# A change to a kernel

A Trainium2 kernel in raw Bass. Each change is traced through the code before it is run; then its result is given, and at the end why.

## The inputs

The reference program's inputs, by name, type and shape:

~~~text
x: float32 [625, 768]
src: int32 [10000]
dst: int32 [10000]
edge_type_4: int32 [10000]
L0_gnn_W1: float32 [4, 768, 768]
L0_gnn_root1: float32 [768, 768]
L0_gnn_b1: float32 [768]
L0_gnn_W2: float32 [4, 768, 768]
L0_gnn_root2: float32 [768, 768]
L0_gnn_b2: float32 [768]
L0_gnn_W3: float32 [4, 768, 768]
L0_gnn_root3: float32 [768, 768]
L0_gnn_b3: float32 [768]
L1_gnn_W1: float32 [768, 768]
L1_gnn_b1: float32 [768]
L1_gnn_W2: float32 [768, 768]
L1_gnn_b2: float32 [768]
L2_gnn_W1: float32 [768, 1024]
L2_gnn_a_src1: float32 [4, 256]
L2_gnn_a_dst1: float32 [4, 256]
L2_gnn_b1: float32 [1024]
L2_gnn_g1: float32 [1024]
L2_gnn_be1: float32 [1024]
L2_gnn_Wr1: float32 [768, 1024]
L2_gnn_br1: float32 [1024]
L2_gnn_W2: float32 [1024, 768]
L2_gnn_a_src2: float32 [1, 768]
L2_gnn_a_dst2: float32 [1, 768]
L2_gnn_b2: float32 [768]
L2_gnn_g2: float32 [768]
L2_gnn_be2: float32 [768]
L2_gnn_Wr2: float32 [1024, 768]
L2_gnn_br2: float32 [768]
L3_gnn_W1: float32 [768, 768]
L3_gnn_a_src1: float32 [8, 96]
L3_gnn_a_dst1: float32 [8, 96]
L3_gnn_b1: float32 [768]
L3_gnn_W2: float32 [768, 768]
L3_gnn_a_src2: float32 [1, 768]
L3_gnn_a_dst2: float32 [1, 768]
L3_gnn_b2: float32 [768]
~~~

## The kernel

This version passes the check below. Parts that the changes do not touch are left out, as marked.

~~~python
from contextlib import ExitStack
import concourse.bass as bass
from concourse import mybir
F32 = mybir.dt.float32
F32R = mybir.dt.float32r
BF16 = mybir.dt.bfloat16
FP16 = mybir.dt.float16
I32 = mybir.dt.int32
I16 = mybir.dt.int16
ALU = mybir.AluOpType
ACT = mybir.ActivationFunctionType
AX = mybir.AxisListType
N = 625
D = 768
E = 10000
BP = 125
NB = N // BP
KC = D // 128
HW = 384
# ... lines 20 to 32 left out
HID = 1024
HEADS2, C2 = 4, 256
HEADS3, C3 = 8, 96
WRING = 10
# ... lines 37 to 44 left out
K8 = HID // 128
# ... lines 46 to 61 left out
AHEAD = WRING - 1
class Attention:
    def __init__(self, before, heads, c, k, pieces, residual, chunk, loops, rows, turned, kept):
        g = before
        self.index = g.index + 1 if g else 0
        self.heads, self.c, self.k, self.pieces, self.residual, self.chunk = heads, c, k, pieces, residual, chunk
        self.loops = loops
        self.w = c + 1
        self.by_head = not residual and heads > 1
# ... lines 71 to 74 left out
        if heads == 1:
            self.units = [(HW, HW + 1), (0, HW)] * NB
        elif residual:
            self.units = [(h * self.w, self.w) for h, b in self.tiles]
        else:
            self.units = [(h * self.w, self.w) for h in range(heads)]
        self.gemm0 = g.gemm0 + len(g.banks) if g else 0
        self.head0 = g.head0 + g.heads if g else 0
# ... lines 83 to 89 stand in the diff
        self.turn_banks = [5, 6, 7] if residual else [4, 5, 6, 7]
        self.parts = []
# ... lines 92 to 95 left out
                else:
                    self.parts[-1][3] = c + 1
# ... lines 98 to 104 stand in the diff
        last = [j for j in range(i) if self.banks[j] == self.banks[i]]
        return self.gemm0 + last[-1] + 1 if last else 0
    def parts_of_tile(self, j):
        return self.part0 + max(i for i, p in enumerate(self.parts) if p[1] == j) + 1
    def parts_of_turn(self, v):
        return self.part0 + max(i for i, p in enumerate(self.parts) if p[0] == v) + 1
    def blocks_of_turn(self, v):
        return self.tile0 * NB + min(4 * (v + 1), len(self.tiles) * NB)
    def turns_within(self, tiles):
        return self.turns if tiles == len(self.tiles) else tiles * NB // 4
# ... lines 115 to 129 stand in the diff
PRE_RING = 4
SCORE_RANGES = ((0, 312), (311, N))
def score_chunks():
    return [(i, p, k) for i, q in enumerate(LAYERS) for p in range(len(q.pieces)) for k in range(q.k)]
# ... lines 134 to 137 left out
    for at in halves:
# ... lines 139 to 145 left out
class Memory:
    def __init__(self, nc):
        base = (nc.sbuf_base + 63) // 64 * 64
        def at(name, shape, dt, offset):
            return nc.alloc_sbuf_tensor_at(name, shape, dt, offset=base + offset)
# ... lines 151 to 162 left out
        bias = h + 6208
# ... lines 164 to 168 left out
        self.xh = at("xT_hi", [128, KC, NX], F32R, x)
        self.xl = at("xT_lo", [128, KC, NX], F32R, x + 15072)
# ... lines 171 to 221 left out
        self.before = at("strictly_before", [128, BP], BF16, tail + 3072)
# ... lines 223 to 246 left out
        self.feat = at("features", [128, 1028 * NB], F32, ah + 15360)
        self.resid = at("residual_product", [128, NB, HID], F32, ah + 35936)
        self.tiles = at("score_tiles", [128, 12, N], F32, ah + 56416)
# ... lines 250 to 254 left out
        self.par = [at("par0", [128, HID], F32, h), at("par1", [128, HID], F32, tail),
                    None, at("par3", [128, HID], F32, x + 40000)]
        self.dest0 = [at("dest_even", [128, HID], F32, ah + 56416 + 25024), self.par[3]]
        self.par0b = at("par0b", [128, D], F32, h + 3072)
        self.xh8 = at("x8T_hi", [128, K8, N], F32R, x)
        self.xl8 = at("x8T_lo", [128, K8, N], F32R, x + 20000)
# ... lines 261 to 275 left out
        self.pre_rows = at("score_a_rows", [128, 2, 2, HW], F32, ah + 15360)
        self.pre_out = at("score_products", [128, 2, HW], F32, ah + 15360 + 6144)
# ... lines 278 to 283 stand in the diff
    with ctx:
        nc.disable_value_cache = True
        mem = Memory(nc)
        ps = ctx.enter_context(nc.psum_tensor("psum", [128, 8 * 512], F32))
        def sem(name):
            return ctx.enter_context(nc.semaphore(name))
# ... lines 290 to 356 left out
        UNITS = 2 * NB
# ... lines 358 to 367 left out
        def bank(b, a=0, e=512, p=BP):
            return ps[0:p, b * 512 + a:b * 512 + e]
# ... lines 370 to 413 left out
        gemm_done = sem("gemm_done")
        gemm_read = sem("gemm_read")
        params_loaded = sem("params_loaded")
# ... lines 417 to 428 left out
        max_done = sem("max_done")
# ... lines 430 to 434 left out
        prob_used = sem("prob_used")
        part_done = sem("part_done")
        z_ready = sem("z_ready")
        part_read = sem("part_read")
        feat_biased = sem("feat_biased")
        rows_added = sem("rows_added")
        bias_added = sem("bias_added")
        mask_done = sem("mask_done")
        mask_read = sem("mask_read")
        layer_ready = sem("layer_ready")
        elu_in = sem("elu_in")
        elu_out = sem("elu_out")
        T_Q = [T_L1 + (1 + i) * UNITS for i in range(4)]
        def score_pieces(off):
            a = off
# ... lines 450 to 472 left out
        def strip(h):
            return mem.resid[0:BP, :, h * C3:(h + 1) * C3]
        def unit_bank(q, u):
            a, width = q.units[u]
            return bank(q.out_bank(u), 0, width)
# ... lines 478 to 483 stand in the diff
        def feat_flat(q, m, a, e):
            v = mem.feat[0:BP, 0:NB * q.heads * q.w].rearrange("p (m n) -> p m n", m=NB)
            return v[:, m, a:e]
        def features_of(q, piece):
            a, width = piece
            h, out = a // q.c, []
            while h * q.c < a + width:
                p, e = max(a, h * q.c), min(a + width, (h + 1) * q.c)
                out.append((h, p - h * q.c, e - h * q.c, p - a))
                h += 1
            return out
# ... lines 495 to 540 left out
        def _(pool):
# ... lines 542 to 545 left out
            nc.gpsimd.memset(mem.before[:, :], 1.0).then_inc(consts_ready, 1)
# ... lines 547 to 609 left out
            lo_split = [ACT_SPLITS]
# ... lines 611 to 679 stand in the diff
        @block.scalar
        def _(act):
            def turn_hi(u0, k, dst_hi, func, m, banks=RING_BANKS):
                for i in range(2):
                    act.wait_ge(turned, u0 + (2 * m + i + 1))
                    u = unit(k, m, i)
                    nc.scalar.activation(unit_out(dst_hi, u), unit_in(turn_bank(2 * m + i, banks), u), func
                                         ).then_inc(xT_hi_ready, 1)
            def read_sweep(s):
# ... lines 689 to 693 left out
                nc.scalar.activation(mem.packed[0:BP, 4, 512:NC], bank(6, 0, TAIL), ACT.Copy).then_inc(sweep_read, 1)
                for m in range(NB):
                    nc.scalar.activation(mem.packed[0:BP, m, 0:512], bank(m), ACT.Copy).then_inc(sweep_read, 1)
            def read_odd(s, m):
# ... lines 698 to 709 left out
                nc.scalar.activation(o, t, ACT.Copy, bias=-SNAP).then_inc(odd_ready, 1)
# ... lines 711 to 751 left out
            def counts_cast(r, m):
                act.wait_ge(decoded, (2 + r // 2) * PER_SWEEP + m + 1)
                p = span(m)
                nc.scalar.activation(mem.adj[r][0:p, m, :], mem.cnt[0:p, r, m, :], ACT.Copy).then_inc(adj_ready, 1)
            for m in range(NB):
                counts_cast(0, m)
            for i in range(H_LAYER):
# ... lines 759 to 764 left out
                if i == NB - 1:
                    nc.scalar.activation(mem.ctot[0:BP, :, :], mem.cnt[0:BP, 0, :, 0:N], ACT.Copy).then_inc(ctot_begun, 1)
# ... lines 767 to 770 left out
            def load_chunk(c):
# ... lines 772 to 774 left out
                if k == 0:
# ... lines 776 to 779 left out
                    for side in range(2):
                        act.dma_start(mem.pre_rows[:, n % 2, side, 0:width],
                                      vec[A_ROWS[i][side]][a:a + width].rearrange("(a n) -> a n", a=1)
                                      .to_broadcast([128, width])).then_inc(pre_rows_loaded[n % 2], 16)
# ... lines 784 to 833 left out
            def load_row(name, row, width):
                act.dma_start(row[0:BP, 0:width],
                              vec[name].rearrange("(a n) -> a n", a=1).to_broadcast([BP, width])
                              ).then_inc(params_loaded, 16)
            chunks_split = [ACT_SPLITS]
            def split_hi(end):
                for c in range(chunks_split[0], min(end, NCHUNKS)):
                    act.wait_ge(raw_loaded[c % RAW], 16 * (c // RAW + 1))
                    act.wait_ge(w_used, c - WRING + 1)
                    nc.scalar.activation(mem.wh[:, c % WRING, :], mem.raw[:, c % RAW, :], ACT.Copy
                                         ).then_inc(w_hi_ready, 1)
                chunks_split[0] = max(chunks_split[0], min(end, NCHUNKS))
            def keep_row(q, h):
                act.wait_ge(row_sent, q.head0 + h + 1)
                if h >= 4:
                    act.wait_ge(g_ready, q.tile0 + (h - 3) * NB)
                a = row_col(q)
                nc.scalar.activation(kept_row(q, h), ps[0:BP, a:a + N], ACT.Copy, scale=1.0 - SLOPE).then_inc(row_kept, 1)
            exps_made = {q.index: 0 for q in LAYERS}
            def exps(q, tiles):
                for v in range(exps_made[q.index], q.turns_within(tiles)):
                    act.wait_ge(g_turned, q.blocks_of_turn(v))
                    last = min(4 * v + 4, len(q.tiles) * NB)
                    for n in range(4 * v, last):
                        h, b = q.tiles[n // NB]
                        t = turned_part(q, v, n, n + 1)
                        ins = nc.scalar.activation(t, t, ACT.Exp, bias=mem.al_src2[0:BP, n % NB, h:h + 1])
                    ins.then_inc(exp_done, 1)
# ... lines 862 to 871 stand in the diff
                            c = 1 if b else 0
                            nc.scalar.activation(mem.al_T[0:2 * q.heads, a + c:e], bank(6 + b, c, e - a, 2 * q.heads), ACT.Copy
                                                 ).then_inc(al_copied, 1)
# ... lines 875 to 883 stand in the diff
                        for h, p, e, off in features_of(q, (a, width)):
                            ins = nc.scalar.activation(feat_flat(q, m, h * q.w + p, h * q.w + e),
                                                       b[:, off:off + e - p], ACT.Copy)
                    ins.then_inc(gemm_read, 1)
                    if g == NB - 1:
                        act.wait_ge(al_turned, q.index + 1)
                        nc.scalar.activation(mem.al[0:BP, :, 0:2 * q.heads],
# ... lines 891 to 900 stand in the diff
                width = q.c if q.index == 0 else HW
                if q.index == 0:
# ... lines 903 to 906 left out
                nc.scalar.activation(dest, bank(q.out_bank(u), 0, width), ACT.Copy, scale=z).then_inc(part_read, 1)
            def turn_hi_unit(u0, k, dst_hi, n, banks):
                act.wait_ge(turned, u0 + n + 1)
                u = unit(k, n // 2, n % 2)
                nc.scalar.activation(unit_out(dst_hi, u), unit_in(turn_bank(n, banks), u), ACT.Copy).then_inc(xT_hi_ready, 1)
            par = mem.par
            act.wait_ge(out_done, OUT_L1 + 4 * NB)
            act.wait_ge(sums_moved, 1)
            for args in (("L2_gnn_b1", par[0], HID), ("L2_gnn_g1", par[1], HID)):
# ... lines 916 to 940 stand in the diff
                if j % 4 == 1 and 0 <= b < NB:
                    norm(2, dest0, dest0)(b)
                n = (j - 9) // 4
                if j % 4 in (1, 2) and 0 <= n < NB:
                    turn_hi_unit(T_Q[1], K8, mem.xh8, 2 * n + j % 4 - 1, X8_BANKS)
            act.wait_ge(layer_ready, NB)
            for args in (("L2_gnn_b2", par[1], D), ("L2_gnn_br2", par[3], D),
                         ("L2_gnn_g2", par[0], D), ("L2_gnn_be2", mem.par0b, D)):
                load_row(*args)
            split_hi(Q0.end + AHEAD)
# ... lines 951 to 962 stand in the diff
                if 0 <= s - 1 < NB:
                    std(4)(s - 1)
                    norm(4, x_res, x_res)(s - 1)
                if s < NB:
# ... lines 967 to 973 stand in the diff
            def elu_exp(h):
                act.wait_ge(elu_in, h + 1)
                if h >= 2:
                    act.wait_ge(layer_ready, NB + h - 1)
# ... lines 978 to 998 left out
        def _(dve):
# ... lines 1000 to 1265 left out
            def score_weights(c):
# ... lines 1267 to 1273 left out
                if i == 2:
                    h0, heads = a // q.c, width // q.c
# ... lines 1276 to 1289 left out
                else:
                    last = None
                    for side in range(2):
                        for h, u, v, off in features_of(q, (a, width)):
                            out = mem.sums[i][:, k, side, h:h + 1] if u == 0 else mem.pre_part[:, k, side:side + 1]
                            last = weight_sum(raw[:, off:off + v - u], mem.pre_rows[:, n % 2, side, off:off + v - u], out)
# ... lines 1296 to 1406 left out
            def masks(n):
# ... lines 1408 to 1412 left out
                row = bank(7, 0, e - a)
# ... lines 1414 to 1456 left out
            def scores_begin(q):
                v = mem.feat[0:BP, 0:NB * q.heads * q.w].rearrange("p (h w) -> p h w", w=q.w)
                link(nc.vector.memset(v[:, :, q.c:q.w], 1.0))
                dve.wait_ge(al_ready, q.index + 1)
# ... lines 1461 to 1464 left out
            def largest(q, h, m):
# ... lines 1466 to 1468 left out
                done = (q.head0 + h) * NB + m
                if done:
                    dve.wait_ge(max_done, done)
# ... lines 1472 to 1475 left out
                ).then_inc(max_done, 1)
            def columns(q, h):
                dve.wait_ge(max_done, (q.head0 + h + 1) * NB)
# ... lines 1479 to 1485 left out
            def probs(q, tiles):
                cnt = mem.cnt_loop if q.loops else mem.ctot
                end = [i for i, part in enumerate(q.parts) if part[0] < q.turns_within(tiles)][-1] + 1
                for v, j, c0, c1 in q.parts[parts_made[q.index]:end]:
# ... lines 1490 to 1492 left out
                    if i >= 0 and c0 == 0:
                        if not q.by_head:
                            dve.wait_ge(part_done, q.unit0 + i + 1)
                        elif i % NB == NB - 1:
                            dve.wait_ge(part_done, q.unit0 + i // NB + 1)
# ... lines 1498 to 1508 left out
            def lo_unit(u0, k, dst_hi, dst_lo, n, banks):
                dve.wait_ge(xT_hi_ready, u0 + n + 1)
                u = unit(k, n // 2, n % 2)
                nc.vector.tensor_tensor(unit_out(dst_lo, u), unit_in(turn_bank(n, banks), u), unit_out(dst_hi, u).bitcast(F32),
                                        ALU.subtract).then_inc(xT_lo_ready, 1)
            def q0_stat(b, f):
                dve.wait_ge(part_read, 4 * b + 2 * f + 2)
                return stat(b, f, dest0(b)[:, f * 512:(f + 1) * 512])
# ... lines 1517 to 1525 stand in the diff
                dve.wait_ge(cols_ready, q.head0 + h + 1)
                dve.wait_ge(row_kept, q.head0 + h + 1)
# ... lines 1528 to 1531 left out
            scores_begin(Q0)
# ... lines 1533 to 1539 left out
            for j in range(4 * NB + 7):
                if j + 3 < 4 * NB:
                    steep_or_flat(Q0, j + 3)
                if j < 4 * NB:
                    h, b = Q0.tiles[j]
                    dve.wait_ge(part_done, j + 1)
                    inverse(mem.z[0:BP, b, h:h + 1], bank(Q0.out_bank(j), C2, C2 + 1), False).then_inc(z_ready, 1)
# ... lines 1547 to 1555 left out
                if j % 4 == 1 and 0 <= b < NB:
                    shift(2)(b)
                b = (j - 7) // 4
                if j % 4 == 3 and 0 <= b < NB:
                    q0_out(b)
                n = (j - 9) // 4
                if j % 4 in (1, 2) and 0 <= n < NB:
                    lo_unit(T_Q[1], K8, mem.xh8, mem.xl8, 2 * n + j % 4 - 1, X8_BANKS)
            def q1_stat(b, half):
                dve.wait_ge(part_read, Q1.unit0 + 2 * b + half + 1)
                a = 0 if half else HW
                return stat(b, 1 - half, x_res(b, a, a + HW))
            def q1_out(b):
                t = x_res(b)
                dve.wait_ge(gained, NB + b + 1)
                link(nc.vector.tensor_tensor(t, t, mem.resid[0:BP, b, 0:D], ALU.add))
                stat(b, 0, x_res(b, 0, HW))
                link(stat(b, 1, x_res(b, HW, D)))
# ... lines 1574 to 1581 left out
            for s in range(NB + 2):
                if s < NB:
                    dve.wait_ge(part_done, Q1.unit0 + 2 * s + 1)
                    inverse(mem.z[0:BP, s, 0:1], bank(Q1.out_bank(2 * s), HW, HW + 1), False).then_inc(z_ready, 1)
# ... lines 1586 to 1595 left out
            def head_read(h):
                dve.wait_ge(part_done, Q2.unit0 + h + 1)
# ... lines 1598 to 1600 left out
                nc.vector.tensor_tensor(t, head_out(h)[:, :, 0:C3], mem.z[0:BP, :, h % 2:h % 2 + 1].to_broadcast([BP, NB, C3]),
                                        ALU.mult).then_inc(part_read, 1)
                dve.wait_ge(part_read, Q2.unit0 + h + 1)
                b = mem.par[1][0:BP, h * C3:(h + 1) * C3].rearrange("p (a c) -> p a c", a=1).to_broadcast([BP, NB, C3])
                nc.vector.tensor_tensor(t, t, b, ALU.add).then_inc(elu_in, 1)
            def head_elu(h):
                dve.wait_ge(elu_out, h + 1)
                e, t = mem.elu[0:BP, h % 2, :, :], strip(h)
# ... lines 1609 to 1615 stand in the diff
                columns(Q2, h)
# ... lines 1617 to 1637 left out
            def last_half(b, half):
                dve.wait_ge(part_done, Q3.unit0 + 2 * b + half + 1)
# ... lines 1640 to 1644 left out
                dve.sem_inc(part_read, 1)
# ... lines 1646 to 1653 left out
            for s in range(NB):
                dve.wait_ge(part_done, Q3.unit0 + 2 * s + 1)
# ... lines 1656 to 1663 left out
        def _(pe):
# ... lines 1665 to 1677 left out
            def gemm_block(o, xh, xl, m, k, c, static, width, stop, owed=False, cols=nodes):
                for j in range(k):
                    if m == 0:
                        pe.wait_ge(w_lo_ready, c + (j + 1))
                    slot = (static + j) % WRING
                    h, l, wh, wl = xh[:, j, cols(m)], xl[:, j, cols(m)], mem.wh[:, slot, 0:width], mem.wl[:, slot, 0:width]
                    ins = nc.tensor.matmul(o, h, wl, start=(j == 0), stop=False, skip_group_check=True)
                    if owed and j == 0:
                        ins.then_inc(w_used, 1)
                    nc.tensor.matmul(o, l, wh, start=False, stop=False, skip_group_check=True)
                    ins = nc.tensor.matmul(o, h, wh, start=False, stop=stop and j == k - 1, skip_group_check=True)
                    if m == NB - 1 and j < k - 1:
                        ins.then_inc(w_used, 1)
                return ins
# ... lines 1692 to 1831 left out
            def product(l, f, i):
# ... lines 1833 to 1840 left out
                gemm_block(bank(ring_bank(u), 0, HW, span(s)), mem.xh, mem.xl, s, KC, l * L0_CHUNKS + k0, k0, HW, True,
                           owed=(i == 0 and l + f != 1), cols=nodes_x).then_inc(h_done, 1)
# ... lines 1843 to 1892 left out
            def gcn_product(layer, f, s):
# ... lines 1894 to 1905 left out
                gemm_block(bank(ring_bank(n), 0, HW, span(s)), mem.xh, mem.xl, s, KC, c, c, HW, True,
                           owed=(layer == 0 and n == 0), cols=nodes_x).then_inc(h_done, 1)
# ... lines 1908 to 1947 left out
                    agg1(layer, f, NB - 1, False)
# ... lines 1949 to 1958 stand in the diff
                n = len(q.pieces)
                c = q.chunk + piece * q.k + j
                slot, width = c % WRING, q.pieces[piece % n][1]
                pe.wait_ge(w_lo_ready, c + 1)
                wh, wl = mem.wh[:, slot, 0:width], mem.wl[:, slot, 0:width]
                for m in range(NB):
# ... lines 1965 to 1971 stand in the diff
                    if owed[0]:
                        ins.then_inc(w_used, 1)
                        owed[0] = False
                    nc.tensor.matmul(o, l, wh, start=False, stop=False, skip_group_check=True)
                    ins = nc.tensor.matmul(o, h, wh, start=False, stop=(j == q.k - 1), skip_group_check=True)
                    if j == q.k - 1:
                        ins.then_inc(gemm_done, 1)
                    elif m == NB - 1:
# ... lines 1980 to 1985 stand in the diff
                w = 2 * q.heads
                for b, (a, e) in enumerate(SCORE_RANGES):
                    for j in range(q.k):
                        o = bank(6 + b, 0, e - a, w)
                        wa_h, wa_l = mem.wa_hi[:, j * w:(j + 1) * w], mem.wa_lo[:, j * w:(j + 1) * w]
                        nc.tensor.matmul(o, wa_l, xh[:, j, a:e], start=(j == 0), stop=False, skip_group_check=True)
                        nc.tensor.matmul(o, wa_h, xl[:, j, a:e], start=False, stop=False, skip_group_check=True)
# ... lines 1993 to 1995 left out
            def turn_scores(q):
                pe.wait_ge(al_copied, 2 * (q.index + 1))
                w = 2 * q.heads
# ... lines 1999 to 2001 left out
                owed[0] = True
# ... lines 2003 to 2009 stand in the diff
                for p, e, a, z in score_pieces(row_col(q)):
                    ins = nc.tensor.matmul(ps[0:BP, p:e], mem.ident[0:w, h:h + 1].to_broadcast([w, BP]),
                                           mem.al_T[0:w, a:z], start=True, stop=True)
                ins.then_inc(row_sent, 1)
            def turn_tile(q, j):
                pe.wait_ge(g_ready, q.tile0 + j + 1)
                ring = len(q.turn_banks)
                for c in range(NB):
                    n = j * NB + c
                    v = n // 4
                    if n % 4 == 0:
                        if v >= ring:
                            pe.wait_ge(prob_ready, q.parts_of_turn(v - ring))
                        elif q.residual:
                            pe.wait_ge(max_done, (q.head0 + q.heads) * NB)
                        else:
                            pe.wait_ge(gemm_read, q.gemm0 + q.turn_banks[v] + 1)
                    nc.tensor.transpose(turned_part(q, v, n, n + 1), g_tile(q, j)[:, nodes(c)], mem.ident[0:BP, 0:BP]
                                        ).then_inc(g_turned, 1)
            def sum_unit(q, j, u):
                h, b = q.tiles[j]
                a, width = q.units[u]
                off = b * q.w if q.by_head else 0
                if u >= q.out_banks and not off:
                    pe.wait_ge(part_read, q.unit0 + u - q.out_banks + 1)
                for k in range(NB):
                    ins = nc.tensor.matmul(bank(q.out_bank(u), off, off + width), blocks(p_tile(q, j))[:, k, :],
                                           feat_flat(q, k, a, a + width), start=(k == 0 and off == 0),
                                           stop=(k == NB - 1), skip_group_check=True)
                    if owed[0]:
                        ins.then_inc(w_used, 1)
                        owed[0] = False
                return ins
            def sum_tile(q, j, between=None):
# ... lines 2044 to 2050 stand in the diff
                    sum_unit(q, j, 2 * j).then_inc(part_done, 1)
                    if between is not None:
                        between()
                    sum_unit(q, j, 2 * j + 1).then_inc(part_done, 1)
                elif q.by_head:
                    sum_unit(q, j, h).then_inc(part_done if b == NB - 1 else prob_used, 1)
# ... lines 2057 to 2063 stand in the diff
                        turn_tile(q, q.turned_at[step])
                    chunk_step(q, xh, xl, 1 + step // q.k, step % q.k)
            def turn_unit(column, u0, n, k, banks):
                used = [p for p in range(n) if turn_bank(p, banks) == turn_bank(n, banks)]
# ... lines 2068 to 2073 left out
            def q0_begin(m):
                if m == NB - 1:
                    early_scores(Q0, mem.xh, mem.xl, T_Q[0])
                first_piece(Q0, mem.xh, mem.xl, T_Q[0], m)
            in_steps((turn_normed(1, T_Q[0]), 0), (q0_begin, 2))
            turn_scores(Q0)
# ... lines 2080 to 2090 stand in the diff
            def q1_first(m):
                first_piece(Q1, mem.xh8, mem.xl8, T_Q[1], m)
            q1_first(0)
            turn_x8(6)
            turn_x8(7)
            q1_first(1)
            q1_first(2)
            turn_x8(8)
            turn_x8(9)
# ... lines 2100 to 2102 left out
            turn_scores(Q1)
            chunks_and_scores(Q1, mem.xh8, mem.xl8)
            def turn_x2(m):
                if m == 0:
                    pe.wait_ge(prob_ready, Q1.parts_of_tile(NB - 1))
# ... lines 2108 to 2114 stand in the diff
            q2_first(1)
            turn_x2(4)
            q2_first(2)
            q2_first(3)
            early_scores(Q2, mem.xh, mem.xl, T_Q[2])
# ... lines 2120 to 2131 left out
            def turn_q2(m):
                pe.wait_ge(layer_ready, NB + HEADS3)
# ... lines 2134 to 2150 left out
    for w, pieces in mats:
        for a, width in pieces:
# ... lines 2153 to 2165 left out
        for piece in PIECES:
# ... lines 2167 to 2201 left out
~~~

## The check

Each version is built for the chip and then run in the instruction-level simulator with its race detector on. The run must end, and the outputs must be finite and agree with the reference within bounds. A version can fail by a data race, a semaphore race, a deadlock, NaN or inf, wrong values, a read of memory that it has not written, or a refusal by the build. The simulator fills memory that was never written with NaN and refuses most reads of bytes that still belong to an earlier tile.

## Change 1, to the kernel above

~~~diff
--- before.py
+++ after.py
@@ -83,7 +83,10 @@
         self.tile0 = g.tile0 + len(g.tiles) if g else 0
         self.unit0 = g.unit0 + len(g.units) if g else 0
         n = len(pieces)
-        self.banks = [b % 8 for b in range(NB * n)] + (list(range(NB)) * n if residual else [])
+        if residual:
+            self.banks = list(range(NB)) * n + [4 if i % 2 and (i < 10 or heads == 1) else 3 for i in range(NB * n)]
+        else:
+            self.banks = [b % 8 for b in range(NB * n)]
         self.end = chunk + (2 if residual else 1) * n * k
         self.rows_at, self.turned_at, self.kept_after = rows, turned, kept
         self.row_bank = 5 if residual else 2
@@ -98,7 +101,7 @@
         self.turns = self.parts[-1][0] + 1
         self.part0 = g.part0 + len(g.parts) if g else 0
         self.turn0 = g.turn0 + g.turns if g else 0
-        self.out_banks = 2 if self.by_head else 4
+        self.out_banks = 2 if self.by_head else 3 if residual else 4
         self.p_ring = {0: 4, 1: 5, 2: 6, 3: 5}[self.index]
         self.g_ring = {0: 2, 1: 3, 2: 3, 3: 3}[self.index]
     def free_count(self, i):
@@ -115,15 +118,14 @@
     def out_bank(self, u):
         return u % self.out_banks
 Q0 = Attention(None, HEADS2, C2, KC, PIECES1, True, BASE_L2, True,
-               {13: (0,), 16: (1,), 19: (2,), 22: (3,)}, {26: 0, 27: 1, 28: 2},
-               {2: ((0, 1), 0), 3: ((2, 3), 0), 4: ((), 3)})
+               {1: (0,), 4: (1,), 7: (2,), 10: (3,)}, {},
+               {0: ((1, (0,), 0), (4, (1,), 0)), 1: ((7, (2,), 0), (10, (3,), 0))})
 Q1 = Attention(Q0, 1, D, K8, PIECES, True, BASE_L2B, True,
-               {9: (0,)}, {13: 0, 14: 1, 15: 2, 17: 3, 18: 4},
-               {1: ((0,), 3), 2: ((), NB)})
+               {1: (0,)}, {4: 0, 5: 1, 6: 2, 7: 3}, {0: ((1, (0,), 0), (5, (), 2), (7, (), 4))})
 Q2 = Attention(Q1, HEADS3, C3, KC, PIECES, False, BASE_L3, False,
-               {1: (0,), 4: (1,)}, {}, {0: ((0, 1), 0)})
+               {1: (0,), 4: (1,)}, {}, {0: ((1, (0,), 0), (4, (1,), 0))})
 Q3 = Attention(Q2, 1, D, KC, PIECES, False, BASE_L3 + 2 * KC, False,
-               {1: (0,)}, {}, {0: ((0,), 0)})
+               {1: (0,)}, {}, {0: ((1, (0,), 0),)})
 LAYERS = (Q0, Q1, Q2, Q3)
 A_ROWS = (("L2_gnn_a_src1", "L2_gnn_a_dst1"), ("L2_gnn_a_src2", "L2_gnn_a_dst2"),
           ("L3_gnn_a_src1", "L3_gnn_a_dst1"), ("L3_gnn_a_src2", "L3_gnn_a_dst2"))
@@ -278,6 +280,7 @@
         self.pre_part = at("score_parts", [128, K8, 2], F32, ah + 15360 + 9216)
         self.z = at("z", [128, NB, 4], F32, cols + 160 * 7)
         self.shift = at("ln_shift", [128, NB], F32, cols + 160 * 7 + 96)
+        self.br1 = [at("br1_first", [128, HW], F32, h + 4096), at("br1_rest", [128, HID - HW], F32, bias + 6272)]
         self.max_scratch = at("max_scratch", [128, N], F32, bias + 6272)
 def program(nc, x, src, dst, etype, weights, rgcn_bias, gcn_bias, vec, out):
     ctx = ExitStack()
@@ -478,6 +481,9 @@
         def dest0(b):
             return mem.dest0[b % 2][0:BP, :]
         X8_BANKS = [4] * 6 + [5, 6, 7, 4]
+        Q0_BESIDE = {0: (4,), 1: (5,), 2: (6,), 3: (7,), 4: (8,), 5: (9,), 6: (10,), 10: (11,), 13: (12,), 15: (13,), 16: (14,)}
+        def br1_row(a, width):
+            return mem.br1[0][0:BP, a:a + width] if a < HW else mem.br1[1][0:BP, a - HW:a - HW + width]
         def feat(q, m, h0=0, h1=None):
             v = mem.feat[0:BP, 0:NB * q.heads * q.w].rearrange("p (m h w) -> p m h w", m=NB, h=q.heads)
             return v[:, m, h0:q.heads if h1 is None else h1, 0:q.c]
@@ -611,69 +617,84 @@
             def split_to(end):
                 split_lo(lo_split[0], max(lo_split[0], end))
                 lo_split[0] = max(lo_split[0], end)
-            def feature_bias(q, row, m):
-                pool.wait_ge(gemm_read, q.gemm0 + NB * len(q.pieces))
-                f = feat(q, m)
-                b = row[0:BP, 0:q.heads * q.c].rearrange("p (h c) -> p h c", h=q.heads)
-                nc.gpsimd.tensor_tensor(f, f, b, ALU.add).then_inc(feat_biased, 1)
+            def q0_feature_bias(p):
+                pool.wait_ge(gemm_read, Q0.gemm0 + NB * (p + 1))
+                f = mem.feat[0:BP, 0:NB * Q0.heads * Q0.w].rearrange("p (m n) -> p m n", m=NB)
+                for h, u, v, off in features_of(Q0, Q0.pieces[p]):
+                    t = f[:, :, h * Q0.w + u:h * Q0.w + v]
+                    b = mem.par[0][0:BP, h * C2 + u:h * C2 + v].rearrange("p (a c) -> p a c", a=1).to_broadcast([BP, NB, v - u])
+                    nc.gpsimd.tensor_tensor(t, t, b, ALU.add).then_inc(feat_biased, 1)
+            def q1_feature_bias(m):
+                pool.wait_ge(gemm_read, Q1.gemm0 + NB * len(Q1.pieces))
+                f = feat_flat(Q1, m, 0, D)
+                nc.gpsimd.tensor_tensor(f, f, mem.par[1][0:BP, 0:D], ALU.add).then_inc(feat_biased, 1)
             def q0_gain(b):
                 pool.wait_ge(normed[2], b + 1)
                 nc.gpsimd.tensor_tensor(dest0(b), dest0(b), mem.par[1][0:BP, :], ALU.mult).then_inc(gained, 1)
-            def q0_residual(p):
-                a, width = Q0.pieces[p]
-                pool.wait_ge(gemm_read, Q0.gemm0 + NB * (len(Q0.pieces) + p + 1))
-                r = mem.resid[0:BP, :, a:a + width]
-                b = mem.par[3][0:BP, a:a + width].rearrange("p (a c) -> p a c", a=1).to_broadcast([BP, NB, width])
-                nc.gpsimd.tensor_tensor(r, r, b, ALU.add).then_inc(bias_added, 1)
+            def q0_residual(i):
+                (a, width), m = Q0.pieces[i // NB], i % NB
+                pool.wait_ge(gemm_read, Q0.gemm0 + NB * len(Q0.pieces) + i + 1)
+                if i == NB:
+                    pool.wait_ge(params_loaded, 16 * 4)
+                r = mem.resid[0:BP, m, a:a + width]
+                nc.gpsimd.tensor_tensor(r, r, br1_row(a, width), ALU.add).then_inc(bias_added, 1)
+            split_to(Q0.chunk + 12)
+            pool.wait_ge(params_loaded, 16 * 3)
+            q0_feature_bias(0)
+            split_to(Q0.chunk + 18)
+            q0_feature_bias(1)
             split_to(Q0.chunk + 26)
-            pool.wait_ge(params_loaded, 16 * 3)
-            for m in range(NB):
-                feature_bias(Q0, mem.par[0], m)
-                split_to(Q0.chunk + 27 + m)
-            split_to(Q0.chunk + 32)
-            q0_residual(0)
-            split_to(Q0.end)
-            for j in range(len(Q0.tiles)):
-                split_to(min(Q0.end + 2 + 2 * max(0, j - 3), Q0.end + AHEAD))
-                if j in (3, 7):
-                    q0_residual(j // 4 + 1)
-                if j >= 11 and (j - 11) % 4 == 0:
-                    q0_gain((j - 11) // 4)
-            for b in range(3, NB):
-                q0_gain(b)
+            q0_feature_bias(2)
+            for i in range(NB * len(Q0.pieces)):
+                if i == 10:
+                    q0_gain(0)
+                elif i == 11:
+                    q0_gain(1)
+                elif i == 12:
+                    q0_gain(2)
+                q0_residual(i)
+                if i == 4:
+                    split_to(Q0.chunk + 32)
+                elif i == 9:
+                    split_to(Q0.end + 2)
+            split_to(Q0.end + 8)
+            q0_gain(3)
+            split_to(Q0.end + AHEAD)
+            q0_gain(4)
             def skip_row(m):
                 x = mem.xres[0:BP, m, :]
                 nc.gpsimd.tensor_tensor(x, x, mem.par[3][0:BP, 0:D], ALU.add).then_inc(rows_added, 1)
             def q1_residual(m):
                 r = mem.resid[0:BP, m, 0:D]
+                pool.wait_ge(gemm_read, Q1.gemm0 + NB * (len(Q1.pieces) + 1) + m + 1)
                 nc.gpsimd.tensor_tensor(r, r, mem.xres[0:BP, m, :], ALU.add).then_inc(bias_added, 1)
             def q1_gain(b):
                 pool.wait_ge(normed[3], b + 1)
                 nc.gpsimd.tensor_tensor(mem.xres[0:BP, b, :], mem.xres[0:BP, b, :], mem.par[0][0:BP, 0:D], ALU.mult
                                         ).then_inc(gained, 1)
-            split_to(Q1.chunk + 18)
-            pool.wait_ge(params_loaded, 16 * 8)
+            split_to(Q1.chunk + 11)
+            pool.wait_ge(params_loaded, 16 * 9)
             nc.gpsimd.tensor_tensor(mem.par[3][0:BP, 0:D], mem.par[3][0:BP, 0:D], mem.par0b[0:BP, :], ALU.add
                                     ).then_inc(rows_added, 1)
             pool.wait_ge(rows_added, 1)
             for m in range(NB):
+                split_to(Q1.chunk + 12 + m)
                 skip_row(m)
-                split_to(Q1.chunk + 19 + m)
-            for j in range(len(Q1.tiles)):
-                split_to(Q1.chunk + 24 + max(0, j - 1))
-                feature_bias(Q1, mem.par[1], j)
-            split_to(Q1.end + 5)
-            pool.wait_ge(gemm_read, Q1.gemm0 + len(Q1.banks))
+            split_to(Q1.chunk + 25)
+            for m in range(NB):
+                q1_feature_bias(m)
+            split_to(Q1.end)
             pool.wait_ge(rows_added, 1 + NB)
-            for m in range(NB):
-                q1_residual(m)
             for b in range(NB):
-                q1_gain(b)
-                split_to(Q1.end + 5 + b)
+                q1_residual(b)
+                if b:
+                    q1_gain(b - 1)
+            split_to(Q1.end + 7)
+            q1_gain(NB - 1)
             split_to(Q2.chunk + 15)
             split_to(Q2.end + AHEAD)
             split_to(NCHUNKS)
-            pool.wait_ge(params_loaded, 16 * 10)
+            pool.wait_ge(params_loaded, 16 * 11)
             for m in range(NB):
                 r = mem.xres[0:BP, m, :]
                 nc.gpsimd.tensor_tensor(r, r, mem.par[1][0:BP, 0:D], ALU.add).then_inc(res_biased, 1)
@@ -862,10 +883,10 @@
                 exps_made[q.index] = max(exps_made[q.index], q.turns_within(tiles))
             def feature_product(q):
                 n = len(q.pieces)
-                for g, bank_ in enumerate(q.banks):
+                for g, bank_ in enumerate(q.banks[0:NB * n]):
                     piece, m = g // NB, g % NB
                     if m == (NB - 1 if piece == 0 else 0):
-                        split_hi(q.chunk + (piece + 1) * q.k + (8 if piece >= n - 1 else 4))
+                        split_hi(q.chunk + (piece + 1) * q.k + 8)
                     if g == NB - 1:
                         act.wait_ge(al_summed, q.index + 1)
                         for b, (a, e) in enumerate(SCORE_RANGES):
@@ -875,9 +896,7 @@
                     act.wait_ge(gemm_done, q.gemm0 + g + 1)
                     a, width = q.pieces[piece % n]
                     b = bank(bank_, 0, width)
-                    if piece >= n:
-                        ins = nc.scalar.activation(mem.resid[0:BP, m, a:a + width], b, ACT.Copy)
-                    elif a % q.c == 0 and width % q.c == 0:
+                    if a % q.c == 0 and width % q.c == 0:
                         ins = nc.scalar.activation(feat(q, m, a // q.c, (a + width) // q.c),
                                                    b.rearrange("p (h c) -> p h c", c=q.c), ACT.Copy)
                     else:
@@ -891,10 +910,21 @@
                                              bank(7, 0, NB * 16).rearrange("p (m h) -> p m h", m=NB)[:, :, 0:2 * q.heads],
                                              ACT.Copy).then_inc(al_ready, 1)
                     if m == NB - 1 and piece in q.kept_after:
-                        heads, tiles = q.kept_after[piece]
-                        for h in heads:
-                            keep_row(q, h)
-                        exps(q, tiles)
+                        for step, heads, tiles in q.kept_after[piece]:
+                            split_hi(q.chunk + q.k + step + 7)
+                            for h in heads:
+                                keep_row(q, h)
+                            exps(q, tiles)
+            def residual_read(q, i):
+                n = len(q.pieces)
+                p, m = i // NB, i % NB
+                if m == NB - 1:
+                    split_hi(q.chunk + (n + p + 1) * q.k + 7)
+                a, width = q.pieces[p]
+                g = NB * n + i
+                act.wait_ge(gemm_done, q.gemm0 + g + 1)
+                nc.scalar.activation(mem.resid[0:BP, m, a:a + width], bank(q.banks[g], 0, width), ACT.Copy
+                                     ).then_inc(gemm_read, 1)
             def out_scaled(q, u, dest):
                 act.wait_ge(z_ready, (u if q.index == 0 else len(Q0.units) + u // 2) + 1)
                 act.wait_ge(part_done, q.unit0 + u + 1)
@@ -916,25 +946,35 @@
                 load_row(*args)
             in_steps((std(1), 0), (norm(1, x_nat, x_res), 1), (hi(T_Q[0], KC, mem.xh), 2))
             act.wait_ge(counts_kept, 1)
-            load_row("L2_gnn_br1", par[3], HID)
+            def load_part(name, row, a, width):
+                act.dma_start(row[0:BP, 0:width],
+                              vec[name][a:a + width].rearrange("(a n) -> a n", a=1).to_broadcast([BP, width])
+                              ).then_inc(params_loaded, 16)
+            load_part("L2_gnn_br1", mem.br1[0], 0, HW)
             feature_product(Q0)
-            act.wait_ge(feat_biased, NB)
+            split_hi(Q0.chunk + 26)
+            act.wait_ge(max_done, HEADS2 * NB)
+            load_part("L2_gnn_br1", mem.br1[1], HW, HID - HW)
+            residual_read(Q0, 0)
+            exps(Q0, 2)
+            residual_read(Q0, 1)
+            exps(Q0, 3)
+            residual_read(Q0, 2)
+            residual_read(Q0, 3)
+            act.wait_ge(feat_biased, 5)
             load_row("L2_gnn_be1", par[0], HID)
             def q0_read(j):
                 h, b = Q0.tiles[j]
-                if h == 0:
-                    if b == 1:
-                        act.wait_ge(bias_added, 3)
-                    if b >= 2:
-                        act.wait_ge(layer_ready, b - 1)
+                if h == 0 and b >= 2:
+                    act.wait_ge(layer_ready, b - 1)
                 out_scaled(Q0, j, dest0(b)[:, h * C2:(h + 1) * C2])
             for j in range(4 * NB + 7):
                 if j < 4 * NB:
                     q0_read(j)
                 if j + 4 <= 4 * NB:
                     exps(Q0, j + 4)
-                if j < 4:
-                    split_hi(Q0.end + 2 * j + 3)
+                for i in Q0_BESIDE.get(j, ()):
+                    residual_read(Q0, i)
                 b = (j - 4) // 4
                 if j % 4 == 0 and 0 <= b < NB:
                     std(2)(b)
@@ -951,12 +991,16 @@
             feature_product(Q1)
             def q1_read(b, half):
                 if half == 0:
-                    act.wait_ge(bias_added, 3 + b + 1)
+                    act.wait_ge(bias_added, 15 + b + 1)
                 a = 0 if half else HW
                 out_scaled(Q1, 2 * b + half, mem.xres[0:BP, b, a:a + HW])
-            split_hi(Q1.end + 5)
+            split_hi(Q1.chunk + 25)
+            exps(Q1, NB)
+            for i in range(NB):
+                residual_read(Q1, i)
             for s in range(NB + 2):
                 if s < NB:
+                    residual_read(Q1, NB + s)
                     q1_read(s, 0)
                 if 0 <= s - 2 < NB:
                     turn_hi(T_Q[2], KC, mem.xh, ACT.Copy, s - 2)
@@ -967,7 +1011,6 @@
                     q1_read(s, 1)
                     std(3)(s)
                     norm(3, x_res, x_res)(s)
-                    split_hi(Q1.end + 6 + s)
             load_row("L3_gnn_b1", par[1], D)
             split_hi(Q1.end + AHEAD)
             feature_product(Q2)
@@ -1517,9 +1560,9 @@
             def q0_out(b):
                 t, r = dest0(b), mem.resid[0:BP, b, :]
                 dve.wait_ge(gained, b + 1)
-                dve.wait_ge(params_loaded, 16 * 4)
+                dve.wait_ge(params_loaded, 16 * 5)
                 link(nc.vector.tensor_tensor(t, t, mem.par[0][0:BP, :], ALU.add))
-                dve.wait_ge(bias_added, 3)
+                dve.wait_ge(bias_added, 11 + b)
                 nc.vector.scalar_tensor_tensor(r, t, 0.0, r, ALU.max, ALU.add).then_inc(layer_ready, 1)
             def steep_or_flat(q, j):
                 h, b = q.tiles[j]
@@ -1609,7 +1652,7 @@
                 link(nc.vector.tensor_scalar(e, e, 1.0, -1.0, ALU.min, ALU.add))
                 nc.vector.scalar_tensor_tensor(t, t, 0.0, e, ALU.max, ALU.add).then_inc(layer_ready, 1)
             scores_begin(Q2)
-            dve.wait_ge(params_loaded, 16 * 9)
+            dve.wait_ge(params_loaded, 16 * 10)
             for h in range(2):
                 for m in range(NB):
                     largest(Q2, h, m)
@@ -1949,10 +1992,13 @@
             owed = [False]
             def first_piece(q, xh, xl, u0, m):
                 pe.wait_ge(xT_lo_ready, u0 + 2 * (m + 1))
-                if q.index in (1, 2) and m < 4:
+                if q.index in (1, 2):
                     before = LAYERS[q.index - 1]
-                    last = max(u for u in range(len(before.units)) if before.out_bank(u) == m)
-                    pe.wait_ge(part_read, before.unit0 + last + 1)
+                    if m < before.out_banks:
+                        last = max(u for u in range(len(before.units)) if before.out_bank(u) == m)
+                        pe.wait_ge(part_read, before.unit0 + last + 1)
+                    else:
+                        pe.wait_ge(gemm_read, before.gemm0 + len(before.banks))
                 gemm_block(bank(q.banks[m], 0, q.pieces[0][1]), xh, xl, m, q.k, q.chunk, q.chunk,
                            q.pieces[0][1], True).then_inc(gemm_done, 1)
             def chunk_step(q, xh, xl, piece, j):
@@ -1965,7 +2011,7 @@
                     g = piece * NB + m
                     if j == 0 and q.free_count(g):
                         pe.wait_ge(gemm_read, q.free_count(g))
-                    if j == 0 and piece == 1 and q.banks[g] == 7:
+                    if j == 0 and piece == 1 and q.banks[g] == 7 and not q.residual:
                         pe.wait_ge(al_ready, q.index + 1)
                     o, h, l = bank(q.banks[g], 0, width), xh[:, j, nodes(m)], xl[:, j, nodes(m)]
                     ins = nc.tensor.matmul(o, h, wl, start=(j == 0), stop=False, skip_group_check=True)
@@ -1980,6 +2026,13 @@
                         ins.then_inc(w_used, 1)
                 if j == q.k - 1:
                     owed[0] = True
+            def residual_unit(q, xh, xl, i):
+                n = len(q.pieces)
+                p, m = i // NB, i % NB
+                g, c, width = NB * n + i, q.chunk + (n + p) * q.k, q.pieces[p][1]
+                pe.wait_ge(gemm_read, q.free_count(g))
+                gemm_block(bank(q.banks[g], 0, width), xh, xl, m, q.k, c, c, width, True, owed=owed[0]).then_inc(gemm_done, 1)
+                owed[0] = m == NB - 1
             def early_scores(q, xh, xl, u0):
                 pe.wait_ge(xT_lo_ready, u0 + 2 * NB)
                 pe.wait_ge(wa_ready, q.index + 1)
@@ -2003,7 +2056,8 @@
             def send_row(q, h):
                 if h == 0:
                     pe.wait_ge(al_ready, q.index + 1)
-                    pe.wait_ge(gemm_read, q.gemm0 + NB * (len(q.pieces) if q.residual else 1))
+                    if not q.residual:
+                        pe.wait_ge(gemm_read, q.gemm0 + NB)
                 else:
                     pe.wait_ge(max_done, (q.head0 + h) * NB)
                 w = 2 * q.heads
@@ -2044,7 +2098,7 @@
                 pe.wait_ge(prob_ready, q.parts_of_tile(j))
                 h, b = q.tiles[j]
                 if j == 0:
-                    pe.wait_ge(gemm_read, q.gemm0 + len(q.banks))
+                    pe.wait_ge(gemm_read, q.gemm0 + NB * len(q.pieces))
                     if q.loops:
                         pe.wait_ge(feat_biased, NB * (q.index + 1))
                 if q.heads == 1:
@@ -2057,7 +2111,7 @@
                 else:
                     sum_unit(q, j, j).then_inc(part_done, 1)
             def chunks_and_scores(q, xh, xl):
-                for step in range((len(q.banks) // NB - 1) * q.k):
+                for step in range((len(q.pieces) - 1) * q.k):
                     for h in q.rows_at.get(step, ()):
                         send_row(q, h)
                     if step in q.turned_at:
@@ -2080,11 +2134,19 @@
             chunks_and_scores(Q0, mem.xh, mem.xl)
             def turn_x8(n):
                 pe.wait_ge(layer_ready, n // 2 + 1)
+                if n == 0:
+                    pe.wait_ge(gemm_read, Q0.gemm0 + NB * len(Q0.pieces) + 10)
                 turn_unit(of(mem.resid), T_Q[1], n, K8, X8_BANKS)
+            for i, tiles in ((0, (0, 1)), (1, (2,)), (2, ()), (3, ())):
+                residual_unit(Q0, mem.xh, mem.xl, i)
+                for j in tiles:
+                    turn_tile(Q0, j)
             for j in range(4 * NB):
                 sum_tile(Q0, j)
                 if j + 3 < 4 * NB:
                     turn_tile(Q0, j + 3)
+                for i in Q0_BESIDE.get(j, ()):
+                    residual_unit(Q0, mem.xh, mem.xl, i)
                 n = (j - 8) // 4
                 if j >= 8 and j % 4 < 2:
                     turn_x8(2 * n + j % 4)
@@ -2108,7 +2170,11 @@
                 turn_normed(4, T_Q[2])(m)
             def q2_first(m):
                 first_piece(Q2, mem.xh, mem.xl, T_Q[2], m)
+            turn_tile(Q1, NB - 1)
+            for i in range(NB):
+                residual_unit(Q1, mem.xh8, mem.xl8, i)
             for b in range(NB):
+                residual_unit(Q1, mem.xh8, mem.xl8, NB + b)
                 sum_tile(Q1, b, (lambda: turn_x2(b - 2)) if b >= 2 else None)
             turn_x2(3)
             q2_first(0)
~~~

### Trace

1. The hunks, in order.
- Attention: residual `banks` get a tail of 3/4, `out_banks` becomes 3, and the `rows_at`, `turned_at` and `kept_after` tables move earlier.
- Memory: `br1` in two parts, at h+4096 (1536 B) and at bias+6272 (2560 B).
- Helpers: `Q0_BESIDE`, `br1_row`.
- Pool: feature bias per piece, residual bias per unit, a new order of `split_to` and gains, `params_loaded` counts raised by one.
- Act: `feature_product` stops before the residual pieces; new `residual_read`; `split_hi` calls moved; br1 loaded by two DMAs.
- DVE: `params_loaded` 5 and 10, `bias_added` 11 + b.
- PE: `first_piece` waits, `residual_unit`, `sum_tile` wait, `turn_x8(0)` wait, new issue order.

2. Banks. For Q0, KC = 6 and there are 3 pieces. The feature banks are 0..4. The tail is 3,4,3,4,... for i = 0..9, then 3 for i = 10..14. Outputs use banks 0..2 and turns use 5..7.
Does unit 0 overwrite unread data? `free_count(15)` finds g = 13 in bank 3, so it waits for `gemm_read` 14. Unit 1 waits for 15. Unit 11 (g = 26) finds g = 25.
`turn_x8(0)` reuses bank 4 and waits for 15 + 10, which is the read of unit 9, the last one there. Units 0..10 are issued by j = 6, and the turn comes at j = 8. In Q1, `q1_first(3)` waits for all of Q0's reads. Banks close.

3. Buffers. par0 ends at h+4096, and br1_first ends at h+5632. It overlaps `par0b` (from h+3072), which is loaded after `act.wait_ge(layer_ready, NB)`. That needs `bias_added` 15, so br1_first has been read.
br1_rest covers `max_scratch`. Its load follows `act.wait_ge(max_done, HEADS2 * NB)`, after Q0's four heads, and the last `q0_out` waits for `bias_added` 15 before Q1's maxima. Closed.

4. Counts. `features_of` gives 2, 2 and 1 pieces, so `feat_biased` still gains 5 for Q0. Row b of piece 2 is unit 10 + b, so `11 + b` is exact. `15 + b + 1` is exact for Q1. The parameter DMAs are b1, g1, br1a (3), br1b (4), be1 (5), four rows (9), L3 b1 (10), L3 b2 (11); the shown waits match those totals.

5. `params_loaded` partial totals. Can the wait of 48 be met early by DMA 4? DMA 4 follows `feature_product(Q0)`, which needs `gemm_done` through chunk+17. PE's last piece waits for lo parts that Pool makes in `split_to(Q0.chunk + 18)`, after its wait of 48. Ordered.
Can the wait of 64 at `i == NB` be met by DMA 5? Pool first waits for `gemm_read` 15 + 6, which Act raises in its loop at j = 1, after `load_row("L2_gnn_be1", ...)`. So DMAs 4 and 5 may both be in flight, and nothing printed waits for DMA 4 in between. The Trainium skill's DMA page says completion is not FIFO per issuing engine, and that two DMAs in flight on one semaphore can satisfy a wait with each other's increments. This is a possible semaphore race on br1_rest, kept open.

6. PE start of Q0 aggregation. Unit 0, then tiles 0 and 1 turned (10 blocks); `exps(Q0, 2)` needs 8. Unit 1, then tile 2 (blocks 10..14). Its turn v = 3 waits for the probabilities of turn 0, whose exponentials came from `exps(Q0, 2)`. Units 2 and 3 wait for reads 0 and 1, which Act issues. No cycle is seen here.

7. Weight splits. `split_hi(end)` runs `range(chunks_split[0], min(end, NCHUNKS))`, so end is exclusive. `split_to(end)` passes the same kind of end to `split_lo`, whose body is left out. The low part is what remains of the raw chunk after the high part, so chunk c's low split needs chunk c's high split. The paired calls `split_hi(Q1.chunk + 25)` and `split_to(Q1.chunk + 25)` use the same convention.
In `residual_read`, the high splits for m = 4 go to `(n + p + 1) * q.k + 7`:
- i = 4: chunk+31, so the last is chunk+30.
- i = 9: chunk+37, so the last is chunk+36.
- i = 14: chunk+43.

Pool asks for chunk+32 after i = 4, and for `Q0.end + 2` = chunk+38 after i = 9 (end = chunk + 36).

8. First stall. After i = 4 Pool makes low parts through chunk+30 and waits for high chunk+31. Units 5..9 need chunks 24..29, which are ready. Act reaches i = 9 at j = 5, and high splits go through +36. Does `w_used` permit that? Chunk+36 needs 27 chunks used, relative to the base; unit 9 is m = 4 and raises `w_used` during chunks 24..28. Yes. Pool resumes and performs i = 5..9. This stall only costs time.

9. Second stall. After `q0_residual(9)`, Pool runs `split_to(Q0.end + 2)`: chunk+36 is available, chunk+37 is not. Which Act line makes high chunk+37? The loop's old `split_hi(Q0.end + 2 * j + 3)` for j < 4 is removed, and so is the residual part of `feature_product` with its `+ 8`. The next caller is `residual_read(Q0, 14)`, placed at j = 16 by `Q0_BESIDE`.

10. Can Act reach j = 16? At j = 8, tile 8 is h = 0, b = 2, and `q0_read` does `act.wait_ge(layer_ready, b - 1)`, that is 1. `layer_ready` 1 comes from DVE's `q0_out(0)`, behind `dve.wait_ge(gained, b + 1)` and `dve.wait_ge(bias_added, 11 + b)`. `gained` 1 comes from `q0_gain(0)`, which Pool runs at i == 10, after the `split_to(Q0.end + 2)` it is stuck in. `bias_added` 11 also needs Pool's i = 10.
The cycle: Pool waits for Act's high chunk+37; Act at j = 8 waits for DVE; DVE waits for Pool. The earlier Q0 steps cannot supply that chunk: `feature_product` reaches chunk+26 and `kept_after` at most chunk+23.

11. Same pattern elsewhere. For Q1 (k = 8, 2 pieces, end = chunk+32), Act's i = 4 gives chunk+31, while Pool runs `split_to(Q1.end)` before `q1_residual(0)`, and `q1_read(0, 0)` waits for that `bias_added`. This would be a second cycle by one chunk.

12. Ranking. The race of step 5 is a possible one: the wait comes several Act iterations after the two loads, and whether it is reported depends on the detector. The cycle of steps 9 and 10 is met on every schedule, given only that a low split waits for its high split. The forecast is a hang during Q0's aggregation, with Pool stuck one chunk short; a reported semaphore race on `params_loaded` is the second possibility.

Verdict before the run: it deadlocks (chance of passing: 10 in 100).

### Result

The version failed with a semaphore race.

~~~text
SemaphoreRace: Pool (I-812) waits for semaphore $193 params_loaded >= 64, which can be met by Activation (I-1935) (incremented it to 64) and also by Activation (I-1960) (incremented it to 80): on hardware the wait may pass after either.
~~~

## Trying a fix

Step 5 of the trace found this race. I-812 is Pool's wait for 16 * 4 at `i == NB`; I-1935, reaching 64, is the `br1_rest` load, and I-1960, reaching 80, is `L2_gnn_be1`. One repair is to order the latter after the former lands. Steps 9 to 11 hold too: `+ 7` starves `split_to`. Likely also, unit 14 reads `xh` after block 0 of `xh8` overwrote its end.

~~~diff
--- before.py
+++ after.py
@@ -482,5 +482,5 @@
             return mem.dest0[b % 2][0:BP, :]
         X8_BANKS = [4] * 6 + [5, 6, 7, 4]
-        Q0_BESIDE = {0: (4,), 1: (5,), 2: (6,), 3: (7,), 4: (8,), 5: (9,), 6: (10,), 10: (11,), 13: (12,), 15: (13,), 16: (14,)}
+        Q0_BESIDE = {0: (4,), 1: (5,), 2: (6,), 3: (7,), 4: (8,), 5: (9,), 6: (10,), 7: (11, 12), 8: (13, 14)}
         def br1_row(a, width):
             return mem.br1[0][0:BP, a:a + width] if a < HW else mem.br1[1][0:BP, a - HW:a - HW + width]
@@ -649,8 +649,4 @@
                 if i == 10:
                     q0_gain(0)
-                elif i == 11:
-                    q0_gain(1)
-                elif i == 12:
-                    q0_gain(2)
                 q0_residual(i)
                 if i == 4:
@@ -659,4 +655,6 @@
                     split_to(Q0.end + 2)
             split_to(Q0.end + 8)
+            q0_gain(1)
+            q0_gain(2)
             q0_gain(3)
             split_to(Q0.end + AHEAD)
@@ -919,6 +917,4 @@
                 n = len(q.pieces)
                 p, m = i // NB, i % NB
-                if m == NB - 1:
-                    split_hi(q.chunk + (n + p + 1) * q.k + 7)
                 a, width = q.pieces[p]
                 g = NB * n + i
@@ -926,4 +922,6 @@
                 nc.scalar.activation(mem.resid[0:BP, m, a:a + width], bank(q.banks[g], 0, width), ACT.Copy
                                      ).then_inc(gemm_read, 1)
+                if m == NB - 1:
+                    split_hi(q.chunk + (n + p + 1) * q.k + 8)
             def out_scaled(q, u, dest):
                 act.wait_ge(z_ready, (u if q.index == 0 else len(Q0.units) + u // 2) + 1)
@@ -963,4 +961,5 @@
             residual_read(Q0, 3)
             act.wait_ge(feat_biased, 5)
+            act.wait_ge(params_loaded, 16 * 4)
             load_row("L2_gnn_be1", par[0], HID)
             def q0_read(j):
~~~

The fifth parameter load now follows the first four landing. High splits reach 32, 38 and 44, matching Pool's ends, and come after the read so that raw slots cannot hold it back. Unit 14 precedes `turn_x8(0)`, hence the write over its input, and Pool takes all residual units before gains 1 and 2. The risks are this new order, the left-out raw ring and node slices, and another overlap of buffers that the first message hid. Chance of passing: 62 in 100.

The patched version deadlocked.

~~~text
DeadlockException: Deadlock detected!
simulate(): machine quiescent with 20 timeline(s) still parked — deadlock:
  core 0 I-16766: parked on DeviceAcquire { device: Engine { engine: PE, component: WAIT_STAGE }, role: OTHER, parts: DeviceParts { mask: 65535, mode: 0 } }
  core 0 I-16766: parked on SemWait { wait: SyncWait { sync_type: semaphore, id: 225, ant_name: Some("layer_ready"), wait_mode: sem_ge_imm, wait_value: Some(5), wait_reg: None }, receive_overhead_ns: 29 }
  core 0 I-16767: parked on DeviceAcquire { device: Engine { engine: PE, component: WAIT_STAGE }, role: OTHER, parts: DeviceParts { mask: 65535, mode: 0 } }
  core 0 I-16768: parked on DeviceAcquire { device: Engine { engine: PE, component: WAIT_STAGE }, role: OTHER, parts: DeviceParts { mask: 65535, mode: 0 } }
[cut]
~~~

### A second try, on top of the first

The parameter race is gone and the Q0 order now runs to its end; a further stall, which the first patch left, shows. The message is cut, but I-16766 is PE waiting for `layer_ready` 5: that is `turn_x8(8)`. The fifth increment comes from `q0_out(4)`, behind `gained` 5, so behind `q0_gain(4)`. Pool runs it after `split_to(Q0.end + AHEAD)`, which with AHEAD = 9 asks for chunk Q0.end + 8. Act's `residual_read(Q0, 14)` splits to Q0.end + 8, exclusive, so its last chunk is Q0.end + 7. The next one comes from `split_hi(Q0.end + AHEAD)`, which Act reaches only after `act.wait_ge(layer_ready, NB)`. Pool, DVE and Act thus wait in a ring. The gain needs no weight chunk, so it belongs before that split. In Q1 the split before the last gain ends at Q1.end + 7, which Act covers.

~~~diff
--- before.py
+++ after.py
@@ -658,6 +658,6 @@
             q0_gain(2)
             q0_gain(3)
+            q0_gain(4)
             split_to(Q0.end + AHEAD)
-            q0_gain(4)
             def skip_row(m):
                 x = mem.xres[0:BP, m, :]
~~~

`q0_gain(4)` then waits only for `normed[2]` 5, so `layer_ready` reaches 5, Act makes the last high chunk, and Pool's split follows. PE's first Q1 piece needs chunks up to Q1.chunk + 7, which it has had. No count changes. What remains is Q1 with its new order, not yet run: its splits match by the printed ends, but bank use in left-out turns or another buffer overlap could still fail. Chance of passing: 66 in 100.

The patched version passed the check.

The message is gone, and moving the gain removed the ring; the patched version was not run on a chip. Against "High splits reach 32, 38 and 44, matching Pool's ends": Pool also asks for Q0.end + AHEAD, 45, before gain 4. The fault is cured. The wait gives up overlap of the last `br1` load with be1. The raw-ring order and `xh` overlap rest on left-out lines; no run tested either alone, nor the later gains.

## Why change 1 failed

An increment that a wait does not count is safe when it is ordered after the wait, or after the increments that the wait counted. Here be1 was ordered after neither: Act issued it without a wait for the fourth DMA, and Pool reaches its wait of 64 only after that issue. Issue order does not help, for the Trainium skill's DMA page says that completion is not FIFO per issuing engine. Before the change `br1` was loaded whole as the third DMA, counted by Pool's wait of 48, and be1 could not meet that wait: it needs `feat_biased`, raised after it.

A chip would be exposed: with 125 partitions that page's rule gives k = 5, so each DMA posts 11 at once, and 48 + 22 passes 64 with `br1[1]` possibly unlanded (not run).

The second fault has its own rule: a split placed before a gain may ask only for chunks that Act makes without that gain's result.

The trace in hindsight. Step 5 found the cause, but step 12 ranked it wrongly: "The race of step 5 is a possible one: the wait comes several Act iterations after the two loads". That delay orders nothing; what counts is whether a wait or dependency separates DMA 4 from be1, and step 5 had found none. Program order also puts Pool's wait at `i == NB` before `split_to(Q0.end + 2)`. Step 4's matching totals did not show which DMA meets them.

The hang of steps 9 and 10 recounts correctly, provided `split_lo` waits for high parts. It was not run as it stood, but the first try's run hung in a ring of the same kind later on, at `split_to(Q0.end + AHEAD)` before `q0_gain(4)`, which the trace never compared with Act's ends. In step 11 chunk+31 is Act's exclusive end, so its last chunk is chunk+30, and the block comes sooner: PE's unit 5 of Q1 itself needs chunk+31. No step compared the late residual units, which read `xh`, with the writes to `xh8`, though both buffers start at `x`.

To carry over. When a change adds a DMA to a counted semaphore or moves a wait on it, check for each partial total that every DMA it does not count is ordered after that wait, or after the increments that the wait counts; elapsed work between them orders nothing.
